# A change to a kernel

A Trainium2 kernel in raw Bass. Each change is traced through the code before it is run; then its result is given, and at the end why.

## The inputs

From the reference program:

~~~python
kernel_name = 'mk_decoder_postln_d1_seqx_r8_986c12'
~~~

The reference program's inputs, by name, type and shape:

~~~text
x: float32 [8, 128, 512]
ctx_4096: float32 [8, 128, 512]
mask_BxSxS2_ff0: float32 [8, 128, 128]
L0_attn_w_qkv: float32 [1536, 512]
L0_attn_b_qkv: float32 [1536]
L0_attn_w_out: float32 [512, 512]
L0_attn_b_out: float32 [512]
L0_xattn_wq: float32 [512, 4096]
L0_xattn_wk: float32 [512, 1024]
L0_xattn_wv: float32 [512, 1024]
L0_xattn_wo: float32 [4096, 512]
L0_ffn_gate_w: float32 [512, 8]
L0_ffn_up_w: float32 [512, 1024]
L0_ffn_down_w: float32 [1024, 512]
L0_ffn_fc1_w: float32 [512, 256]
L0_ffn_fc2_w: float32 [256, 512]
L0_ffn_expert_w: float32 [256, 256]
L0_ffn_ln_gamma: float32 [512]
L0_ffn_ln_beta: float32 [512]
~~~

## The kernel

This version passes the check below. Parts that the changes do not touch are left out, as marked.

~~~python
from contextlib import ExitStack
import concourse.bass as bass
from concourse import mybir
F32 = mybir.dt.float32
F32R = mybir.dt.float32r
ALU = mybir.AluOpType
ACT = mybir.ActivationFunctionType
AX = mybir.AxisListType
P = 128
B = 8
S = 128
D = 512
# ... lines 13 to 16 left out
DH = D // HS
HG = 4
NG = 8
# ... lines 20 to 23 left out
def product(eng, out, stationary, moving, first, last):
    for n, (i, j) in enumerate(PASSES):
        mm = eng.matmul(out, stationary[i], moving[j], start=first and n == 0,
                        stop=last and n == len(PASSES) - 1)
    return mm
def wait(eng, sem, value):
    if value > 0:
        eng.wait_ge(sem, value)
def by_batch(t):
    return t.rearrange("p (b s) -> p b s", s=S)
class Chip:
    ALIGN = 32
    SMALL, VALUES, POOL = 29 * 1024, 32512, 32512 + 32 * 1024
# ... lines 37 to 40 left out
        self.psum = ctx.enter_context(nc.psum_tensor("banks", [P, 8, D], F32))
    def sem(self, name):
        return self.ctx.enter_context(self.nc.semaphore(name))
# ... lines 44 to 55 left out
    def bank(self, i):
        return self.psum[:, i, :]
class Rows:
    def __init__(self, chip, name, x, ident, power, xT, bank):
        sem = lambda s: chip.sem(f"{name}_{s}")
        self.x, self.ident, self.power, self.xT, self.bank = x, ident, power, xT, bank
# ... lines 62 to 64 left out
        self.s_row, self.s_tp, self.s_hi, self.s_lo = sem("row"), sem("tp"), sem("hi"), sem("lo")
# ... lines 66 to 79 left out
    def transpose(self, eng, b):
        eng.wait_ge(self.s_row, b + 1)
        wait(eng, self.s_lo, b)
        for c in range(C):
            mm = eng.transpose(self.bank[:, c * S:(c + 1) * S], self.x[:, b, c * P:(c + 1) * P], self.ident)
# ... lines 85 to 96 left out
        sem = lambda s: chip.sem(f"{name}_{s}")
        self.stage = stage
        self.s_piece = [sem(f"piece{i}") for i in range(self.SLOTS)]
        self.s_hi, self.s_lo = sem("hi"), sem("lo")
# ... lines 101 to 120 left out
        sem = lambda name: chip.sem("heads_" + name)
# ... lines 122 to 147 left out
class ProjectSelf:
# ... lines 149 to 151 left out
    VALUES = AHEAD + C
# ... lines 153 to 163 left out
        sem = lambda name: chip.sem("A_" + name)
# ... lines 165 to 167 left out
        self.xT = [chip.pool(f"A_xT{i}", 72 + 16 * i, [P, C, NT], F32R) for i in range(2)]
# ... lines 169 to 179 left out
        self.s_bias, self.s_hi, self.s_lo, self.s_acc = sem("bias"), sem("hi"), sem("lo"), sem("acc")
# ... lines 181 to 247 left out
    def chunk(self, eng, i, c):
# ... lines 249 to 257 left out
        mm = product(eng, self.acc[i % len(self.acc)], st, mv, c == 0, c == C - 1)
        if c == C - 1:
            mm.then_inc(self.s_acc, 1)
    def first_tiles(self, eng):
        for c in range(C):
# ... lines 263 to 268 left out
            for i, acc in enumerate(self.acc):
                eng.matmul(acc, self.weights(0, c, 0)[:, i * P:(i + 1) * P], x[1], start=False, stop=False)
                mm = eng.matmul(acc, self.weights(0, c, 1)[:, i * P:(i + 1) * P], x[0], start=False, stop=c == C - 1)
# ... lines 272 to 314 left out
        hi, lo = (self.tiles[i % self.heads.RING][:, j, :] for j in range(2))
# ... lines 316 to 338 left out
class AttendSelf:
    LT, LV, TURNED = 3, 8, 6
    NS = B * NG
    PAIR = NG // 2
# ... lines 343 to 351 left out
        sem = lambda name: chip.sem("B_" + name)
        pool = lambda name, kb, shape, dt=F32: chip.pool("B_" + name, kb, shape, dt)
        self.before, self.heads, self.v, self.x1, self.cT, self.trig = before, heads, v, x1, cT, trig
        self.rows, self.ring, self.kv_d, self.dram = rows, ring, kv_d, dram
# ... lines 356 to 372 left out
        self.pj = [chip.bank(6), chip.bank(7)]
        self.s_pj, self.s_cos, self.s_sin, self.s_sum = sem("pj"), sem("cos"), sem("sin"), sem("sum")
# ... lines 375 to 377 left out
        self.s_tp, self.s_turned, self.s_pv = sem("tp"), [sem("turned0"), sem("turned1")], sem("pv")
        self.s_ohi, self.s_olo, self.s_y, self.s_z = sem("ohi"), sem("olo"), sem("y"), sem("z")
        self.s_bout, self.s_x, self.s_xadd = sem("bout"), [sem(f"x{b}") for b in range(B)], sem("xadd")
# ... lines 381 to 396 left out
    def sync(self, eng):
        loaded = Ring.SLOTS
        sources = self.sources()
        for n in range(self.STEPS):
# ... lines 401 to 406 left out
            if n < self.NS and n % NG == 1:
                eng.dma_start(self.x1[:, n // NG, :], self.dram["x_nat"][:, n // NG, :]).then_inc(self.s_x[n // NG], 16)
            if n == 1:
                eng.wait_ge(self.before.s_vlo, self.before.QK)
# ... lines 411 to 428 left out
            if n == self.NS + 1:
                eng.wait_ge(self.s_sc, self.NS)
# ... lines 431 to 435 left out
            if n == self.NS + 4:
                eng.wait_ge(self.s_pv, self.NS // 2)
# ... lines 438 to 446 left out
    def gpsimd(self, eng, n):
# ... lines 448 to 452 left out
        if n % NG == 5:
# ... lines 454 to 456 left out
            eng.wait_ge(self.s_x[b], 16)
            eng.tensor_tensor(self.x1[:, b, :], self.x1[:, b, :], self.bout[:, :], ALU.add).then_inc(self.s_xadd, 1)
        j = self.tile("k", n, 1)
        if j is not None:
            eng.wait_ge(self.s_cos, j + 1)
            eng.wait_ge(self.s_sin, j + 1)
            wait(eng, self.s_kout[j % 2], 16 * (j // 2))
            t1, t2 = self.t1[j % 2][:, :], self.t2[j % 2][:, :]
            eng.tensor_tensor(self.k_out[j % 2][:, :, :], by_batch(t1), by_batch(t2), ALU.add).then_inc(self.s_sum, 1)
# ... lines 466 to 483 left out
    def scalar_pieces(self, eng, n):
        for i in self.splits(n):
# ... lines 486 to 488 left out
            elif kind == "v":
                eng.wait_ge(self.before.s_acc, self.before.QK)
                wait(eng, self.s_pj, 16 * (j // C))
            self.ring.hi(eng, i, self.target(i)[0])
    def copy_turned(self, eng, m):
        eng.wait_ge(self.s_tp, m + 1)
# ... lines 495 to 500 left out
    def value_hi(self, eng, j):
        eng.wait_ge(self.s_pj, self.FILL.index(("v", j)) + 1)
        wait(eng, self.s_vout[j % 2], 16 * (j // 2))
        eng.activation(self.v_out[:, j % 2, :, 0, :], by_batch(self.pj[1]), ACT.Copy).then_inc(self.s_vhi, 1)
# ... lines 505 to 526 left out
    def scalar_end(self, eng):
        self.value_hi(eng, len(self.FILL) // 2 - 1)
        self.copy_turned(eng, self.NS - 2)
# ... lines 530 to 538 left out
    def project(self, eng, f, part):
        kind, i = self.FILL[f]
        out = self.pj[f % 2]
        if part == 0:
            if f == 1:
                eng.wait_ge(self.before.s_val, len(self.before.order))
            elif f > 1:
                eng.wait_ge(self.s_sin if kind == "k" else self.s_vlo, i)
            if kind == "k" and i < 2:
                eng.wait_ge(self.before.s_lo, self.before.CONTEXT + C * (i + 1))
            if kind == "k":
                eng.wait_ge(self.ring.s_lo, self.piece_at["k", i // 2] + 1)
        for c in range(2 * part, 2 * part + 2):
# ... lines 552 to 554 left out
            else:
                if i % B == 0:
                    eng.wait_ge(self.ring.s_lo, self.piece_at["v", i // B * C + c] + 1)
                st = [t[:, c, i % B * S:(i % B + 1) * S] for t in self.cT]
                mv = [t[:, c, :] for t in self.wv]
            mm = product(eng, out, st, mv, c == 0, c == C - 1)
        if part == 1:
            mm.then_inc(self.s_pj, 1)
    def scores(self, eng, n):
        G = n % NG
        if n == 0:
            eng.wait_ge(self.before.s_ident, 32)
# ... lines 567 to 570 left out
        for i in range(2):
            j = 2 * (G % self.PAIR) + i
            mm = eng.matmul(self.sc[n % 2][:, 2 * S * i:2 * S * (i + 1)], self.heads.q[G // self.PAIR][:, j, :],
                            self.heads.k[G // self.PAIR][:, j, :], start=True, stop=True)
        mm.then_inc(self.s_sc, 1)
    def transpose(self, eng, m):
        eng.wait_ge(self.s_norm, m + 1)
        wait(eng, self.s_turned[(m - 1) % 2], (m + 1) // 2)
        for h in range(HG):
            mm = eng.transpose(self.tp[:, h * S:(h + 1) * S], self.prob[:, m % 4, h * S:(h + 1) * S], self.before.ident)
        mm.then_inc(self.s_tp, 1)
    def weigh(self, eng, k):
# ... lines 583 to 585 left out
        if k == 0:
            eng.wait_ge(self.before.s_pad, 1)
        if c == 0:
            eng.wait_ge(self.before.s_val, self.before.QK + b + 1)
            wait(eng, self.s_olo, b - 1)
        for second in range(2):
            for q in range(HG):
                head = 2 * q + second
                at = VW // HS * 2 * (4 * c + q) + DH * second
                mm = eng.matmul(self.ov[b % 2][32 * q:32 * q + 32, c * S:(c + 1) * S], self.v[:, b, at:at + 2 * DH],
                                self.pT[:, (2 * k + head // HG) % self.TURNED, head % HG * S:(head % HG + 1) * S],
                                start=second == 0, stop=second == 1)
        mm.then_inc(self.s_pv, 1)
    def close(self, eng, b, chunks):
        if 0 in chunks:
# ... lines 601 to 603 left out
            wait(eng, self.rows.s_lo, b)
            if b == 0:
                eng.wait_ge(self.ring.s_lo, self.piece_at["o", C - 1] + 1)
        for c in chunks:
            mm = product(eng, self.yb, [t[:, c, :] for t in self.oT], [t[:, c, :] for t in self.wout], c == 0, c == C - 1)
        if C - 1 in chunks:
            mm.then_inc(self.s_y, 1)
# ... lines 611 to 628 left out
    def tensor_end(self, eng):
        self.transpose(eng, self.NS - 3)
        for k in range(2):
            self.weigh(eng, self.NS // 2 - 4 + k)
        self.transpose(eng, self.NS - 2)
        self.cross.project(eng, 0, (0, 1))
        self.transpose(eng, self.NS - 1)
        self.weigh(eng, self.NS // 2 - 2)
        self.cross.project(eng, 0, (2, 3))
        self.turn(eng, B - 2)
        self.weigh(eng, self.NS // 2 - 1)
# ... lines 640 to 645 left out
    def minima(self, eng, n):
# ... lines 647 to 649 left out
        wait(eng, self.s_tp, n - 3)
        wait(eng, self.s_exp, n - 3)
        eng.memset(self.carrier[:, n:n + 1], 0.0)
        for h in range(HG):
            last = eng.tensor_tensor_reduce(
                self.prob[:, n % 4, h * S:(h + 1) * S], self.sc[n % 2][:, h * S:(h + 1) * S],
                self.heads.causal, 1.0, 3e38, ALU.add, ALU.min, self.top[:, n % 4, h:h + 1])
# ... lines 657 to 661 left out
    def copy_odd(self, eng, m):
        eng.wait_ge(self.s_tp, m + 1)
        wait(eng, self.s_pv, (m - self.TURNED) // 2 + 1)
        eng.tensor_copy(self.pT[:, m % self.TURNED, :], self.tp).then_inc(self.s_turned[1], 1)
    def output_lo(self, eng, b):
        eng.wait_ge(self.s_ohi, b + 1)
        eng.tensor_tensor(self.oT[1][:, :, :], self.ov[b % 2].rearrange("p (c s) -> p c s", c=C),
                          self.oT[0][:, :, :].bitcast(F32), ALU.subtract).then_inc(self.s_olo, 1)
    def value_lo(self, eng, j):
        eng.wait_ge(self.s_vhi, j + 1)
        eng.tensor_tensor(self.v_out[:, j % 2, :, 1, :], by_batch(self.pj[1]),
                          self.v_out[:, j % 2, :, 0, :].bitcast(F32), ALU.subtract).then_inc(self.s_vlo, 1)
    def add_row(self, eng, b):
# ... lines 675 to 677 left out
        eng.tensor_tensor(row, self.yb, row, ALU.add).then_inc(self.s_z, 1)
        eng.wait_ge(self.s_z, b + 1)
        self.rows.statistics(eng, b)
    def vector(self, eng, n):
# ... lines 682 to 697 left out
        if j is not None:
            eng.wait_ge(self.s_pj, self.FILL.index(("k", j)) + 1)
            wait(eng, self.s_sum, j - 1)
            if j == 1:
                eng.wait_ge(self.before.s_vlo, self.before.QK)
            eng.tensor_tensor(by_batch(self.t1[j % 2][:, :]), by_batch(self.pj[0]), cos, ALU.mult).then_inc(self.s_cos, 1)
        j = self.tile("k", n, 1)
        if j is not None:
            t2, bank = self.t2[j % 2], self.pj[0]
            eng.tensor_tensor(by_batch(t2[0:64, :]), by_batch(bank[64:128, :]), sin[0:64], ALU.mult)
            eng.tensor_tensor(by_batch(t2[64:128, :]), by_batch(bank[0:64, :]), sin[64:128], ALU.mult).then_inc(self.s_sin, 1)
# ... lines 709 to 714 left out
    def vector_end(self, eng):
        self.inverse(eng, self.NS - 1)
        self.copy_odd(eng, self.NS - 3)
        self.value_lo(eng, len(self.FILL) // 2 - 1)
        self.rows.normalise(eng, B - 2)
        self.copy_odd(eng, self.NS - 1)
# ... lines 721 to 730 left out
class AttendCross:
    Q = HG
    NS = NG * B
# ... lines 734 to 737 left out
    STEPS = NS + 3
    SLOTS = 5
    PLAIN = 2 * 2 * HG
    AT = 7
# ... lines 742 to 747 left out
    def __init__(self, chip, before, x1, trig, rows, ring, first, kv_d, dram):
        sem = lambda name: chip.sem("C_" + name)
        pool = lambda name, kb, shape, dt=F32: chip.pool("C_" + name, kb, shape, dt)
        self.before, self.x1, self.trig, self.rows, self.ring, self.first = before, x1, trig, rows, ring, first
        self.kv_d, self.dram, self.after = kv_d, dram, None
        self.w = [[pool(f"w{j}{lo}", (120, 124, 32, 128)[j] + 2 * lo, [P, D], F32R) for lo in range(2)] for j in range(self.Q)]
        self.wo = [[[pool(f"wo{i}{j}{lo}", (0, 56)[i] + 4 * j + 2 * lo, [P, D], F32R) for lo in range(2)]
                    for j in range(self.Q)] for i in range(2)]
        self.kv = [pool(f"kv{i}", 44 + 1.5 * i, [P, KV], F32R) for i in range(self.SLOTS)]
        self.q = [pool(f"q{i}", (104, 112, 88)[i], [P, self.Q, HALF]) for i in range(3)]
# ... lines 758 to 760 left out
        self.T_sums = {i: pool(f"T_sum{i}", kb, [P, 2, 2, HALF]) for i, kb in ((1, 16), (2, 24), (4, 36))}
        self.T_sums[3] = chip.at("C_T_sum3", Chip.VALUES, [P, B, 2, C, S], F32)
        self.p1, self.e, self.p5, self.h = (pool(n, 136 + 2 * i, [P, D]) for i, n in enumerate(("p1", "e", "p5", "h")))
        self.x22, self.x12 = ([pool(f"{n}{c}", kb + 2 * c, [P, D]) for c in range(2)] for n, kb in (("x22", 136), ("x12", 140)))
        self.prob = pool("prob", 132, [P, 2, D])
        self.o = [pool(f"o{lo}", 52 + 2 * lo, [P, D], F32R) for lo in range(2)]
        self.pT = [pool(f"pT{lo}", 72 + 2 * lo, [P, D], F32R) for lo in range(2)]
        self.mask = pool("mask", 76, [P, B, S])
        self.t2, self.t1 = pool("t2", 80, [P, 2, D]), pool("t1", 84, [P, 2, D])
        self.carrier = chip.small("C_carrier", [P, 1])
# ... lines 771 to 783 stand in the diff
        self.s_tp, self.s_phi, self.s_plo, self.s_pv = sem("tp"), sem("phi"), sem("plo"), sem("pv")
        self.s_ohi, self.s_olo, self.s_y, self.s_add = sem("ohi"), sem("olo"), sem("y"), sem("add")
    def live(self, n, lag=0):
        return 0 <= n - lag < self.NS
    def pair(self, r):
        return divmod(r - self.PLAIN, 4)
    def query(self, r):
        half, j = r // self.Q, r % self.Q
        if r >= self.PLAIN:
            k, i = self.pair(r)
            half, j = 2 * (k // 2 + 2) + i // 2, 2 * (k % 2) + i % 2
        return by_batch(self.q[half % 3][:, j, :])
    def tiles(self, n):
        if n < self.Q:
            return (n + self.PRE,)
        if n < 2 * self.Q:
            return (2 * n, 2 * n + 1)
        return (n + 6,) if self.PLAIN <= n + 6 < self.TILES else ()
    def preparing(self, n):
        k, phase = divmod(n - self.AT + 4, 4)
        return (k, phase) if 0 <= k < self.PAIRS else (None, 0)
    def multiplying(self, n):
        k, phase = divmod(n - self.AT, 4)
# ... lines 807 to 826 left out
    def T_part(self, i, lo, c):
        if i == 3:
            return self.rows.xT[:, 4:8, lo, c, :]
        return by_batch(self.T[i][:, lo, c, :])
    def T_sum(self, i, c):
        return self.T_sums[3][:, 4:8, 1, c, :] if i == 3 else by_batch(self.T_sums[i][:, 1, c, :])
# ... lines 833 to 835 left out
    def done_at(self, i):
# ... lines 837 to 839 left out
        return self.AT - 4 + 4 * k + j
# ... lines 841 to 846 left out
    def sync(self, eng, after):
        eng.wait_ge(self.before.s_pj, len(self.before.FILL))
        for i in range(2):
            eng.wait_ge(self.before.s_kout[i], 16 * B)
            eng.wait_ge(self.before.s_vout[i], 16 * B)
        loaded = self.EARLY
        for n in range(self.NS):
            if self.SLOTS <= n + 3 < self.NS:
# ... lines 855 to 866 left out
    def exponentials(self, eng, n):
        if self.live(n):
            eng.wait_ge(self.s_top, n + 1)
            wait(eng, self.s_rden, n - 1)
            for h in range(self.Q):
# ... lines 872 to 875 left out
    def scalar_turned(self, eng, n):
        if n == 2:
            self.exponentials(eng, 1)
        if self.live(n, 2):
            eng.wait_ge(self.s_tp, n - 1)
            wait(eng, self.s_pv, n - 2)
            eng.activation(self.pT[0][:, :], self.tp, ACT.Copy).then_inc(self.s_phi, 1)
# ... lines 883 to 888 stand in the diff
            eng.activation(self.o[0][:, :], self.ov, ACT.Copy).then_inc(self.s_ohi, 1)
        if n == 0:
            self.negate_mask(eng)
        if n != 1:
            self.exponentials(eng, n)
# ... lines 894 to 900 stand in the diff
            if kind == "wq":
                eng.wait_ge(self.s_pj, i - self.Q + 1)
            else:
                wait(eng, self.s_y, B * (g - 1))
            self.piece_hi(eng, i)
    def blocks_hi(self, eng, n):
        k, phase = self.preparing(n)
        if k is not None and phase == 2:
            eng.wait_ge(self.s_pj, self.PLAIN if k else self.PLAIN - 3)
# ... lines 910 to 918 left out
        if k is not None and phase == 3:
# ... lines 920 to 922 left out
            eng.wait_ge(self.s_pj, self.PLAIN if k else self.PLAIN - 2)
            b, at = self.staged(k, 1)
            eng.activation(self.block(k, 6, 0), b[:, 256:512].rearrange("p (c n) -> p c n", c=2), ACT.Copy)\
               .then_inc(self.ring.s_hi, 1)
    def sum_hi(self, eng, k, i):
# ... lines 928 to 934 stand in the diff
    def copy_products(self, eng, n):
        k, phase = self.multiplying(n)
        if k is None:
            return
        if phase == 0:
            eng.wait_ge(self.s_st, 7 * k + 1)
            wait(eng, self.s_u, 3 * (k - 1) + 1)
            if k == 0:
                eng.wait_ge(self.s_t, self.T_RAW[3, 1])
            eng.activation(self.p1[:, :], self.alpha, ACT.Copy).then_inc(self.s_p1, 1)
        if phase == 2:
            eng.wait_ge(self.s_st, 7 * k + 5)
            if k > 0:
# ... lines 948 to 964 stand in the diff
    def transpose(self, eng, n):
        if self.live(n, 2):
            eng.wait_ge(self.s_norm, n - 1)
            wait(eng, self.s_phi, n - 2)
            wait(eng, self.s_plo, n - 2)
            for h in range(self.Q):
                mm = eng.transpose(self.tp[:, h * S:(h + 1) * S], self.prob[:, n % 2, h * S:(h + 1) * S],
                                   self.before.before.ident)
            mm.then_inc(self.s_tp, 1)
    def scores(self, eng, n):
        if self.live(n):
            g, s = n // B, n % B
            if n == 0:
                eng.wait_ge(self.before.s_top, self.before.NS)
            if n % self.Q == 0:
                eng.wait_ge(self.s_sum, n + (6 if n >= self.PLAIN and s == 0 else 4))
# ... lines 981 to 984 left out
            for h in range(self.Q):
                mm = eng.matmul(self.sc[:, h * S:(h + 1) * S], self.q[(2 * g + s // 4) % 3][:, h, tok], keys, start=True, stop=True)
            mm.then_inc(self.s_sc, 1)
    def outputs(self, eng, n):
        if self.live(n, 3):
# ... lines 990 to 993 left out
            if m % B == 0:
                eng.wait_ge(self.ring.s_lo, self.first + self.ORDER.index(("wo", m // B, self.Q - 1)) + 1)
            for h in range(self.Q):
                mm = product(eng, self.yb, [t[:, h * S:(h + 1) * S] for t in self.o],
                             [t[:, :] for t in self.wo[m // B % 2][h]], h == 0, h == self.Q - 1)
            mm.then_inc(self.s_y, 1)
    def values(self, eng, n):
        if self.live(n, 2):
# ... lines 1002 to 1006 left out
            product(eng, self.ov, v, [t[:, :] for t in self.pT], True, True).then_inc(self.s_pv, 1)
    def queries(self, eng, n):
        if n < self.AT:
            self.project(eng, 2 * n + 2)
            self.project(eng, 2 * n + 3)
        k, phase = self.multiplying(n)
        if k is None:
            return
        x = lambda half, inner: [self.rows.xT[:, 4 * half:4 * half + 4, lo, 2 * inner:2 * inner + 2, :] for lo in range(2)]
        t = lambda i: [self.T[i][:, lo, :, :] for lo in range(2)]
        if phase == 0:
            wait(eng, self.s_e, k)
            self.block_product(eng, k, 0, self.alpha, x(0, 0), (True, True))
            self.rotated(eng, k - 1, 0)
            self.block_product(eng, k, 1, self.beta, x(0, 1), (True, True))
        if phase == 1:
            if k == 0:
                eng.wait_ge(self.s_Tlo, 4)
                eng.wait_ge(self.s_sin, self.PLAIN)
# ... lines 1026 to 1029 left out
        if phase == 2:
            if k == 0:
                eng.wait_ge(self.s_Tlo, 6)
# ... lines 1033 to 1035 left out
        if phase == 3:
            if k == 0:
                eng.wait_ge(self.s_Tlo, 8)
# ... lines 1039 to 1042 left out
    def rotated(self, eng, k, i):
        if k >= 0:
            eng.wait_ge(self.s_sin, self.PLAIN + 4 * k + i + 1)
    def block_product(self, eng, k, i, bank, moved, ends, chunks=(0, 1)):
        if i in (1, 6):
            eng.wait_ge(self.ring.s_lo, self.staged(k, i == 6)[1] + 1)
        else:
            eng.wait_ge(self.s_block, 5 * k + max(i, 1))
        for c in chunks:
            mv = [t[:, c, :] if len(t.shape) == 3 else t[:, :, c, :] for t in moved]
            mm = product(eng, bank, [self.block(k, i, lo)[:, c, :] for lo in range(2)], mv, ends[0] and c == 0,
                         ends[1] and c == 1)
        if 1 in chunks:
            mm.then_inc(self.s_st, 1)
    def tensor_first(self, eng, n):
        if n == 0:
            self.project(eng, self.PRE)
        self.project(eng, n + self.PRE + 1, range(2))
        self.transpose(eng, n)
        self.project(eng, n + self.PRE + 1, range(2, C))
        self.scores(eng, n)
# ... lines 1064 to 1070 stand in the diff
            eng.wait_ge(self.s_pj, r + 1)
        else:
            self.tile_from_products(eng, r)
        wait(eng, self.s_sum, r - 1)
        self.times_cos(eng, r, self.source(r))
# ... lines 1076 to 1078 left out
    def times_cos(self, eng, r, src):
        cos = self.trig[:, 0, :].unsqueeze(1).broadcast_to([P, 4, S])
        eng.tensor_tensor(by_batch(self.t1[:, r % 2, :]), by_batch(src), cos, ALU.mult).then_inc(self.s_cos, 1)
    def times_sin(self, eng, r, src):
        t2, sin = self.t2[:, r % 2, :], self.trig[:, 1, :].unsqueeze(1).broadcast_to([P, 4, S])
        eng.tensor_tensor(by_batch(t2[0:64, :]), by_batch(src[64:128, :]), sin[0:64], ALU.mult)
        eng.tensor_tensor(by_batch(t2[64:128, :]), by_batch(src[0:64, :]), sin[64:128], ALU.mult).then_inc(self.s_sin, 1)
    def add_products(self, eng, n):
# ... lines 1087 to 1089 left out
        if phase == 1:
# ... lines 1091 to 1094 left out
            eng.tensor_tensor(self.e[:, :], self.alpha, self.p1[:, :], ALU.add).then_inc(self.s_e, 1)
        if phase == 2:
            eng.wait_ge(self.s_e, k + 1)
            eng.wait_ge(self.s_st, 7 * k + 4)
            eng.tensor_tensor(self.p5[:, :], self.delta, self.e[:, :], ALU.add).then_inc(self.s_p5, 1)
    def tile_from_products(self, eng, r):
# ... lines 1101 to 1107 left out
        elif i == 1:
            eng.wait_ge(self.s_h1, k + 1)
        else:
            eng.wait_ge(self.s_p5, k + 1)
        bank = (self.beta, self.gamma, self.delta)[i]
# ... lines 1113 to 1152 stand in the diff
                eng.wait_ge(self.s_negated, 1)
                eng.wait_ge(self.before.s_kout[1], 16 * B)
            eng.wait_ge(self.s_sc, n + 1)
            wait(eng, self.s_tp, n - 1)
            wait(eng, self.s_exp, n - 1)
            eng.memset(self.carrier[:, :], 0.0)
            for h in range(self.Q):
                last = eng.tensor_tensor_reduce(
                    self.prob[:, n % 2, h * S:(h + 1) * S], self.sc[:, h * S:(h + 1) * S],
                    self.mask[:, n % B, :], 1.0, 3.4e38, ALU.add, ALU.min, self.top[:, n % 2, h:h + 1])
            last.then_inc(self.s_top, 1)
    def inverse(self, eng, m):
        if 0 <= m < self.NS:
# ... lines 1166 to 1168 left out
    def turned_lo(self, eng, m):
        if 0 <= m < self.NS:
            eng.wait_ge(self.s_phi, m + 1)
            eng.tensor_tensor(self.pT[1][:, :], self.tp, self.pT[0][:, :].bitcast(F32),
                              ALU.subtract).then_inc(self.s_plo, 1)
    def output_lo(self, eng, m):
        if 0 <= m < self.NS:
            eng.wait_ge(self.s_ohi, m + 1)
            eng.tensor_tensor(self.o[1][:, :], self.ov, self.o[0][:, :].bitcast(F32), ALU.subtract).then_inc(self.s_olo, 1)
    def vector_first(self, eng, n):
        if n < 2:
            self.rotate(eng, n + self.PRE)
        self.inverse(eng, n - 1)
        self.turned_lo(eng, n - 2)
        self.minima(eng, n)
        self.output_lo(eng, n - 2)
        if n == 2:
# ... lines 1186 to 1191 stand in the diff
        self.inverse(eng, n - 1)
        self.turned_lo(eng, n - 2)
        if tiles:
            self.times_sin(eng, tiles[0], self.source(tiles[0]))
        self.minima(eng, n)
        if self.live(n, 3):
            m = n - 3
            eng.wait_ge(self.s_y, m + 1)
            row = self.x1[:, m % B, :]
            eng.tensor_tensor(row, self.yb, row, ALU.add).then_inc(self.s_add, 1)
        self.output_lo(eng, n - 2)
# ... lines 1203 to 1208 stand in the diff
    def tile_sum(self, eng, r):
        eng.wait_ge(self.s_cos, r + 1)
        eng.wait_ge(self.s_sin, r + 1)
        if r == 2 * self.Q:
            for i in range(2):
                eng.wait_ge(self.before.s_vout[i], 16 * B)
        t1, t2 = self.t1[:, r % 2, :], self.t2[:, r % 2, :]
        eng.tensor_tensor(self.query(r), by_batch(t1), by_batch(t2), ALU.add).then_inc(self.s_sum, 1)
    def gpsimd(self, eng, n):
        if self.live(n, 1):
            eng.wait_ge(self.s_rden, n)
            e = self.prob[:, (n - 1) % 2, :].rearrange("p (h s) -> p h s", h=self.Q)
            eng.tensor_tensor(e, e, self.rden[:, (n - 1) % 2, :].unsqueeze(2).broadcast_to([P, self.Q, S]),
# ... lines 1222 to 1227 stand in the diff
            eng.wait_ge(self.s_p7, k + 1)
            eng.tensor_tensor(self.e[:, :], self.e[:, :], self.h[:, :], ALU.add).then_inc(self.s_h1, 1)
            eng.wait_ge(self.s_h1, k + 1)
            eng.tensor_tensor(self.h[:, :], self.h[:, :], self.p5[:, :], ALU.add).then_inc(self.s_h2, 1)
        self.blocks_lo(eng, n)
        for m in (1, 2) if n == 2 else (n,):
# ... lines 1234 to 1239 stand in the diff
            return
        a, b = self.staged(k, 0)[0], self.staged(k, 1)[0]
        S2, S1, S3, S4 = (self.raw_block(k, i) for i in range(2, 6))
        if phase == 1:
            wait(eng, self.s_st, 7 * (k - 1) + 2)
            if k == 0:
                for i in range(2):
                    eng.wait_ge(self.before.s_kout[i], 16 * B)
            else:
                eng.wait_ge(self.s_pj, self.PLAIN)
            self.wait_staged(eng, k)
            eng.tensor_tensor(S1, b[:, 0:256], b[:, 256:512], ALU.add).then_inc(self.s_raw, 1)
            eng.wait_ge(self.s_raw, 4 * k + 1)
            eng.tensor_tensor(S2, S1, a[:, 0:256], ALU.subtract).then_inc(self.s_raw, 1)
            eng.tensor_tensor(S3, a[:, 0:256], b[:, 0:256], ALU.subtract).then_inc(self.s_raw, 1)
            eng.wait_ge(self.s_raw, 4 * k + 2)
            eng.tensor_tensor(S4, a[:, 256:512], S2, ALU.subtract).then_inc(self.s_raw, 1)
# ... lines 1257 to 1268 left out
    def block_lo(self, eng, k, i, src):
        hi = self.block(k, i, 0).rearrange("p c n -> p (c n)")
        lo = self.block(k, i, 1).rearrange("p c n -> p (c n)")
        eng.tensor_tensor(lo, src, hi.bitcast(F32), ALU.subtract).then_inc(self.ring.s_lo if i in (1, 6) else self.s_block, 1)
class FeedForward:
    M, L, E = 8, 2, 8
# ... lines 1275 to 1285 left out
    def __init__(self, chip, before, x1, rows, ring, first, power, zg, dram):
        sem = lambda name: chip.sem("D_" + name)
        pool = lambda name, kb, shape, dt=F32: chip.pool("D_" + name, kb, shape, dt)
        self.before, self.x2, self.rows, self.ring, self.first = before, x1, rows, ring, first
# ... lines 1290 to 1305 left out
        self.late = [chip.bank(6), chip.bank(7)]
        self.acc = [chip.bank(0), chip.bank(1), chip.bank(6)]
        self.dn, self.rt = [chip.bank(2), chip.bank(5)], chip.bank(3)
        self.gt, self.tg = [chip.bank(4), chip.bank(3)], chip.bank(5)
# ... lines 1310 to 1326 left out
    def bank(self, i):
        return self.late[i] if i < self.L else self.acc[(i - self.L) % len(self.acc)]
# ... lines 1329 to 1331 left out
    def frees_slot_at(self, n):
        if n < Ring.SLOTS:
            return self.before.done_at(self.before.PIECES - Ring.SLOTS + n)
# ... lines 1335 to 1339 left out
    def sync(self, eng):
        for n in range(self.DOWN, len(self.PIECES)):
            self.load_piece(eng, n)
            if n == self.DOWN:
                eng.wait_ge(self.before.s_sum, self.before.TILES)
# ... lines 1345 to 1350 left out
    def piece_hi(self, eng, n):
        kind, j = self.PIECES[n]
        if kind == "up" and j in (5, 7):
            eng.wait_ge(self.before.s_y, self.before.NS - B)
        elif kind != "down":
            eng.wait_ge(self.before.s_st, 7 * self.before.PAIRS)
        if kind == "down":
            eng.wait_ge(self.before.s_pv if j < C else self.before.s_y, self.before.NS)
        self.ring.hi(eng, self.first + n, self.w[kind, j][0][:, :])
    def relu(self, eng, i):
# ... lines 1361 to 1363 left out
        eng.activation(self.pos[:, r % 2, :], self.bank(i), ACT.Relu).then_inc(self.s_pos, 1)
    def tile_hi(self, eng, i):
# ... lines 1366 to 1371 left out
        else:
            eng.wait_ge(self.s_acc, i + 1)
            eng.activation(hi, self.bank(i), ACT.Copy).then_inc(self.s_thi, 1)
# ... lines 1375 to 1390 left out
    def scalar_ahead(self, eng, n):
        if self.TAKE <= n < self.TAKE + B:
            self.rows.hi(eng, n - self.TAKE)
        for i in self.SPLIT.get(n, ()):
# ... lines 1395 to 1401 left out
    def scalar(self, eng):
        begun = self.before.STEPS
# ... lines 1404 to 1422 left out
    def tile(self, eng, i):
        kind, m, h = self.tiles[i]
        if i < self.L:
            eng.wait_ge(self.before.s_sin, self.before.TILES - 1 + i)
        elif i < self.L + 2:
            eng.wait_ge(self.before.s_top, self.before.NS)
# ... lines 1429 to 1435 left out
        eng.wait_ge(self.ring.s_lo, self.first + needs[kind])
        if (kind, m) == ("up", 0):
            eng.wait_ge(self.rows.s_lo, 4 * h + 4)
        whole = lambda *piece: [t[:, :] for t in self.w[piece]]
        if kind == "lat":
            for e in range(self.L):
                mm = product(eng, self.bank(i), [t[:, e * 256 + m * P:e * 256 + (m + 1) * P] for t in whole("exp", 0)],
                             whole("fc2", e), e == 0, e == self.L - 1)
        else:
            for c in range(C):
# ... lines 1446 to 1449 left out
                mm = product(eng, self.bank(i), st, [self.rows.xT[:, 4 * h:4 * h + 4, lo, c, :] for lo in range(2)],
                             c == 0, c == C - 1)
        mm.then_inc(self.s_acc, 1)
# ... lines 1453 to 1469 left out
    def gates(self, eng):
        eng.wait_ge(self.s_glo, 1)
        eng.wait_ge(self.rows.s_lo, B)
        eng.wait_ge(self.before.s_add, self.before.NS)
        eng.wait_ge(self.before.s_olo, self.before.NS)
        for h in range(2):
            for c in range(C):
                x = [self.rows.xT[:, 4 * h:4 * h + 4, lo, c, :] for lo in range(2)]
                eng.matmul(self.gt[h][0:2 * self.E, :], self.ghl[:, c, :], x[0], start=c == 0, stop=False)
                mm = eng.matmul(self.gt[h][0:self.E, :], self.ghl[:, c, 0:self.E], x[1], start=False, stop=c == C - 1)
            mm.then_inc(self.s_gt, 1)
    def turn_gates(self, eng):
        eng.wait_ge(self.s_gcopy, 2)
        eng.wait_ge(self.s_fold, 1)
        for b in range(B):
            mm = eng.matmul(self.tg[:, b * self.E:(b + 1) * self.E], self.gT[0:2 * self.E, b // 4, b % 4 * S:(b % 4 + 1) * S],
                            self.fold[0:2 * self.E, :], start=True, stop=True)
        mm.then_inc(self.s_tg, 1)
    def tensor_rows(self, eng, b):
# ... lines 1489 to 1491 left out
        for l in range(self.L):
            mm = product(eng, self.rt, [t[:, here] for t in self.hT[self.M + l]], [t[:, :] for t in self.wlat[l]],
                         l == 0, l == self.L - 1)
        mm.then_inc(self.s_rt, 1)
# ... lines 1496 to 1498 left out
        for m in range(self.M):
            if h == 0:
                eng.wait_ge(self.ring.s_lo, self.first + self.DOWN + m + 1)
            eng.wait_ge(self.s_tlo, self.number["up", m, h] + 1)
            mm = product(eng, self.dn[b % 2], [t[:, here] for t in self.hT[m]], [t[:, :] for t in self.w["down", m]],
                         m == 0, m == self.M - 1)
        mm.then_inc(self.s_dn, 1)
    def tensor(self, eng):
        begun = self.before.STEPS
# ... lines 1508 to 1520 left out
    def square(self, eng, i):
# ... lines 1522 to 1526 left out
        eng.tensor_tensor(self.sq[:, r % 2, :], self.bank(i), self.pos[:, r % 2, :], ALU.mult).then_inc(self.s_sq, 1)
    def tile_lo(self, eng, i):
        hi, lo = self.dest(i)
        eng.wait_ge(self.s_thi, i + 1)
        src = self.sq[:, self.rank(i) % 2, :] if self.is_up(i) else self.bank(i)
        eng.tensor_tensor(lo, src, hi.bitcast(F32), ALU.subtract).then_inc(self.s_tlo, 1)
# ... lines 1533 to 1539 left out
    def mean_and_variance(self, eng, z, count):
# ... lines 1541 to 1545 left out
        eng.tensor_scalar(var, var, EPS, None, ALU.add).then_inc(self.s_var, 1)
    def routes(self, eng):
# ... lines 1548 to 1554 left out
        eng.tensor_tensor(self.route[:, :], self.best[:, :, 0], self.best[:, :, 1], ALU.add).then_inc(self.s_route, 1)
    def vector_rows(self, eng, b):
# ... lines 1557 to 1560 left out
        eng.tensor_tensor(z, self.dn[b % 2], self.routed[:, :], ALU.add).then_inc(self.s_z, 1)
# ... lines 1562 to 1564 left out
        eng.scalar_tensor_tensor(out=zg, in0=z, scalar=self.moments[:, 0:1], in1=gamma,
                                 op0=ALU.subtract, op1=ALU.mult).then_inc(self.s_gamma, 1)
# ... lines 1567 to 1569 left out
        eng.scalar_tensor_tensor(out=row, in0=zg, scalar=self.rstd[:, 0:1], in1=row,
                                 op0=ALU.mult, op1=ALU.add).then_inc(self.s_res, 1)
# ... lines 1572 to 1574 left out
        eng.tensor_scalar(row, row, self.moments[:, 0:1], self.rstd[:, 0:1], ALU.subtract, ALU.mult).then_inc(self.s_ln2, 1)
# ... lines 1576 to 1578 left out
    def vector_between(self, eng, n):
        if self.STATS <= n < self.STATS + B:
            eng.wait_ge(self.before.s_add, n - 2)
# ... lines 1582 to 1587 left out
    def vector(self, eng):
        begun = self.before.STEPS
        for k in range(self.MT - (begun - self.FIRST)):
            self.vector_ahead(eng, begun + k)
            self.vector_tile(eng, self.L + begun - self.FIRST + k)
            if k == 4:
                eng.wait_ge(self.s_ghi, 1)
                eng.tensor_tensor(self.ghl[:, :, self.E:2 * self.E], self.gate[:, :].rearrange("p (c e) -> p c e", c=C),
                                  self.ghl[:, :, 0:self.E].bitcast(F32), ALU.subtract).then_inc(self.s_glo, 1)
                ident = self.rows.ident[0:2 * self.E, 0:2 * self.E]
                eng.tensor_tensor(self.fold[0:2 * self.E, :], ident[:, 0:self.E], ident[:, self.E:2 * self.E],
                                  ALU.add).then_inc(self.s_fold, 1)
# ... lines 1600 to 1609 left out
        hi, lo = self.w[self.PIECES[n]]
# ... lines 1611 to 1631 left out
def decoder_layer(nc, x_nat, xT0, ctxT, mask, wqkvT, bqk, bv, woutT, bout, wq, wk, wv, wo, gate, up, down, fc1, fc2,
# ... lines 1633 to 1636 left out
    with ExitStack() as ctx:
        chip = Chip(nc, ctx)
# ... lines 1639 to 1645 left out
        xT = chip.at("xT", Chip.VALUES, [P, B, 2, C, S], F32R)
# ... lines 1647 to 1651 left out
        rows = [Rows(chip, "first", x1, ident, power, xT, chip.bank(5)),
                Rows(chip, "second", x1, ident, power, xT, chip.bank(7))]
# ... lines 1654 to 1732 left out
    return alibi, trig, np.eye(P, dtype=np.float32)
# ... lines 1734 to 1738 left out
    rows = lambda w: w.reshape(-1, P, w.shape[1]).transpose(1, 0, 2)
# ... lines 1740 to 1776 left out
~~~

## The check

Each version is built for the chip and then run in the instruction-level simulator with its race detector on. The run must end, and the outputs must be finite and agree with the reference within bounds. A version can fail by a data race, a semaphore race, a deadlock, NaN or inf, wrong values, a read of memory that it has not written, or a refusal by the build. The simulator fills memory that was never written with NaN and refuses most reads of bytes that still belong to an earlier tile.

## Change 1, to the kernel above

~~~diff
--- before.py
+++ after.py
@@ -771,13 +771,14 @@
         self.top = chip.small("C_top", [P, 2, self.Q])
         self.total, self.rden = chip.small("C_total", [P, 2, self.Q]), chip.small("C_rden", [P, 2, self.Q])
         self.sc, self.tp, self.ov, self.yb = chip.bank(0), chip.bank(2), chip.bank(3), chip.bank(4)
-        self.pj = [chip.bank(6), chip.bank(7)]
+        self.pj = [chip.bank(6), chip.bank(7), chip.bank(1), chip.bank(5)]
         self.alpha, self.beta, self.gamma, self.delta = (chip.bank(i) for i in (1, 5, 6, 7))
         self.s_mask, self.s_kv = sem("mask"), [sem(f"kv{i}") for i in range(self.SLOTS)]
         self.s_st, self.s_p1, self.s_e, self.s_p5, self.s_p7 = sem("st"), sem("p1"), sem("e"), sem("p5"), sem("p7")
         self.s_u, self.s_h1, self.s_h2 = sem("u"), sem("h1"), sem("h2")
         self.s_raw, self.s_bhi, self.s_block = sem("raw"), sem("bhi"), sem("block")
         self.s_x, self.s_t, self.s_Thi, self.s_Tlo = sem("x"), sem("t"), sem("Thi"), sem("Tlo")
+        self.s_parts = sem("parts")
         self.s_pj, self.s_cos, self.s_sin, self.s_sum = sem("pj"), sem("cos"), sem("sin"), sem("sum")
         self.s_sc, self.s_negated, self.s_top, self.s_exp = sem("sc"), sem("negated"), sem("top"), sem("exp")
         self.s_rden, self.s_norm = sem("rden"), sem("norm")
@@ -883,6 +884,8 @@
     def scalar(self, eng, n):
         if n == 2:
             self.pieces_hi(eng, 1)
+        if n == self.AT + 1:
+            self.copy_products(eng, self.AT)
         if self.live(n, 2):
             eng.wait_ge(self.s_pv, n - 1)
             wait(eng, self.s_y, n - 2)
@@ -894,7 +897,8 @@
             self.pieces_hi(eng, n)
         self.blocks_hi(eng, n)
         self.T_hi(eng, n)
-        self.copy_products(eng, n)
+        if n != self.AT:
+            self.copy_products(eng, n)
     def pieces_hi(self, eng, n):
         for i in self.splits(n):
             kind, g, j = self.ORDER[i]
@@ -928,7 +932,8 @@
         eng.wait_ge(self.s_raw, 4 * k + (2, 1, 3, 4)[i - 2])
         eng.activation(self.block(k, i, 0), self.raw_block(k, i).rearrange("p (c n) -> p c n", c=2), ACT.Copy).then_inc(self.s_bhi, 1)
     def T_hi(self, eng, n):
-        for i in {6: (1, 2), 7: (3, 4)}.get(n, ()):
+        if n in self.HI_AT:
+            i = self.HI[self.HI_AT.index(n)]
             for c in range(2):
                 eng.wait_ge(self.s_t, self.T_RAW[i, c])
                 eng.activation(self.T_part(i, 0, c), self.T_sum(i, c), ACT.Copy).then_inc(self.s_Thi, 1)
@@ -948,17 +953,19 @@
                 eng.wait_ge(self.s_cos, self.PLAIN + 4 * k)
                 eng.wait_ge(self.s_sin, self.PLAIN + 4 * k)
             eng.activation(self.h[:, :], self.gamma, ACT.Copy).then_inc(self.s_p7, 1)
+    def pj_of(self, r):
+        return self.pj[r % 2 if r < 2 * self.Q else r % 4]
     def project(self, eng, r, chunks=range(C)):
         g, j, half = r // (2 * self.Q), r % self.Q, r // self.Q % 2
         if 0 in chunks:
             eng.wait_ge(self.ring.s_lo, self.first + 2 * self.Q * g + j + 1)
             if r < 2:
                 eng.wait_ge(self.before.s_vlo if r else self.before.s_sin, len(self.before.FILL) // 2)
-            wait(eng, self.s_sin, r - 1)
+            wait(eng, self.s_sin, r - 1 if r < 2 * self.Q + 2 else r - 3)
             if r % self.Q == 0 and g == 0:
                 eng.wait_ge(self.rows.s_lo, 4 * half + 4)
         for c in chunks:
-            mm = product(eng, self.pj[r % 2], [t[:, c * P:(c + 1) * P] for t in self.w[j]],
+            mm = product(eng, self.pj_of(r), [t[:, c * P:(c + 1) * P] for t in self.w[j]],
                          [self.rows.xT[:, 4 * half:4 * half + 4, lo, c, :] for lo in range(2)], c == 0, c == C - 1)
         if C - 1 in chunks:
             mm.then_inc(self.s_pj, 1)
@@ -1064,7 +1071,7 @@
         self.values(eng, n)
     def source(self, r):
         if r < self.PLAIN:
-            return self.pj[r % 2]
+            return self.pj_of(r)
         return (self.beta, self.gamma, self.delta, self.h[:, :])[self.pair(r)[1]]
     def rotate_first(self, eng, r):
         if r < self.PLAIN:
@@ -1113,40 +1120,37 @@
         eng.tensor_tensor(bank, bank, (self.p1, self.e, self.p5)[i][:, :], ALU.add)\
            .then_inc(self.s_u, 1)
         eng.wait_ge(self.s_u, 3 * k + i + 1)
+    HI, HI_AT = (1, 2, 4, 3), (5, 6, 7, 8)
     T_RAW = {(1, 0): 1, (1, 1): 2, (2, 0): 3, (2, 1): 4, (4, 0): 5, (4, 1): 6, (3, 0): 7, (3, 1): 8}
+    def part(self, half, lo, c):
+        return self.rows.xT[:, 4 * half:4 * half + 4, lo, c, :].bitcast(F32)
     def token_sums(self, eng, n):
-        part = lambda half, lo, c: self.rows.xT[:, 4 * half:4 * half + 4, lo, c, :].bitcast(F32)
-        raw = self.T_sum
+        raw, x12, x22 = self.T_sum, [by_batch(t[:, :]) for t in self.x12], [by_batch(t[:, :]) for t in self.x22]
         for c in range(2):
             if n == 3:
-                eng.tensor_tensor(raw(1, c), part(0, 0, c), part(0, 1, c), ALU.add).then_inc(self.s_x, 1)
-                if c == 0:
-                    eng.wait_ge(self.before.s_tp, self.before.NS)
-                eng.tensor_tensor(by_batch(self.x12[c][:, :]), part(1, 0, c), part(1, 1, c), ALU.add).then_inc(self.s_x, 1)
+                eng.tensor_tensor(raw(1, c), self.part(0, 0, c), self.part(0, 1, c), ALU.add).then_inc(self.s_x, 1)
             if n == 4:
-                eng.wait_ge(self.s_x, 4)
-                eng.tensor_tensor(raw(1, c), by_batch(self.x12[c][:, :]), raw(1, c), ALU.subtract).then_inc(self.s_t, 1)
-                eng.tensor_tensor(by_batch(self.x22[c][:, :]), part(1, 0, 2 + c), part(1, 1, 2 + c), ALU.add)\
-                   .then_inc(self.s_x, 1)
+                eng.wait_ge(self.s_x, c + 1)
+                eng.wait_ge(self.s_parts, c + 1)
+                eng.tensor_tensor(raw(1, c), x12[c], raw(1, c), ALU.subtract).then_inc(self.s_t, 1)
             if n == 5:
-                eng.wait_ge(self.s_x, 6)
-                eng.wait_ge(self.s_t, 2)
-                eng.tensor_tensor(raw(2, c), by_batch(self.x22[c][:, :]), raw(1, c), ALU.subtract).then_inc(self.s_t, 1)
-                eng.tensor_tensor(raw(4, c), part(0, 0, 2 + c), part(0, 1, 2 + c), ALU.add).then_inc(self.s_x, 1)
+                eng.wait_ge(self.s_t, c + 1)
+                eng.wait_ge(self.s_parts, c + 3)
+                eng.tensor_tensor(raw(2, c), x22[c], raw(1, c), ALU.subtract).then_inc(self.s_t, 1)
             if n == 6:
-                eng.wait_ge(self.s_x, 8)
-                eng.wait_ge(self.s_t, 4)
+                eng.wait_ge(self.s_t, c + 3)
+                eng.wait_ge(self.s_parts, c + 5)
                 eng.tensor_tensor(raw(4, c), raw(4, c), raw(2, c), ALU.subtract).then_inc(self.s_t, 1)
             if n == 7:
                 eng.wait_ge(self.s_pj, self.PLAIN)
-                eng.tensor_tensor(raw(3, c), by_batch(self.x22[c][:, :]), by_batch(self.x12[c][:, :]), ALU.subtract)\
-                   .then_inc(self.s_t, 1)
-        for i in {7: (1, 2), 8: (3, 4)}.get(n, ()):
-            for c in range(2):
-                eng.wait_ge(self.s_Thi, 2 * i - 1 + c)
-                eng.wait_ge(self.s_t, 6)
-                eng.tensor_tensor(self.T_part(i, 1, c), raw(i, c), self.T_part(i, 0, c).bitcast(F32), ALU.subtract)\
-                   .then_inc(self.s_Tlo, 1)
+                eng.wait_ge(self.s_parts, c + 3)
+                eng.tensor_tensor(raw(3, c), x22[c], x12[c], ALU.subtract).then_inc(self.s_t, 1)
+    def token_lo(self, eng, i):
+        for c in range(2):
+            eng.wait_ge(self.s_Thi, 2 * self.HI.index(i) + 1 + c)
+            eng.wait_ge(self.s_t, {1: 4, 2: 6, 3: 8, 4: 6}[i])
+            eng.tensor_tensor(self.T_part(i, 1, c), self.T_sum(i, c), self.T_part(i, 0, c).bitcast(F32), ALU.subtract)\
+               .then_inc(self.s_Tlo, 1)
     def minima(self, eng, n):
         if self.live(n):
             if n == 0:
@@ -1186,6 +1190,10 @@
             self.rotate(eng, n + self.PRE)
     def vector(self, eng, n):
         tiles = self.tiles(n)
+        if n == self.AT + 1:
+            self.token_lo(eng, 2)
+        if n == self.AT + 2:
+            self.token_lo(eng, 3)
         self.add_products(eng, n - 1)
         if tiles:
             self.rotate_first(eng, tiles[0])
@@ -1203,6 +1211,10 @@
         for r in tiles[1:]:
             self.rotate(eng, r)
         self.token_sums(eng, n)
+        if n == self.AT:
+            self.token_lo(eng, 1)
+        if n == self.AT + 2:
+            self.token_lo(eng, 4)
     def piece_lo(self, eng, i):
         hi, lo = self.target(i)
         self.ring.lo(eng, self.first + i, hi, lo)
@@ -1222,6 +1234,7 @@
                               ALU.mult).then_inc(self.s_norm, 1)
         for r in self.tiles(n):
             self.tile_sum(eng, r)
+        self.token_parts(eng, n)
         k, phase = self.multiplying(n - 1)
         if k is not None and phase == 2:
             eng.wait_ge(self.s_p5, k + 1)
@@ -1234,6 +1247,20 @@
             if n != 1:
                 for i in self.splits(m):
                     self.piece_lo(eng, i)
+    def token_parts(self, eng, n):
+        if n == 3:
+            eng.wait_ge(self.rows.s_lo, B)
+            eng.wait_ge(self.before.s_tp, self.before.NS)
+        for c in range(2):
+            if n == 3:
+                eng.tensor_tensor(by_batch(self.x12[c][:, :]), self.part(1, 0, c), self.part(1, 1, c), ALU.add)\
+                   .then_inc(self.s_parts, 1)
+            if n == 4:
+                eng.tensor_tensor(by_batch(self.x22[c][:, :]), self.part(1, 0, 2 + c), self.part(1, 1, 2 + c), ALU.add)\
+                   .then_inc(self.s_parts, 1)
+            if n == 5:
+                eng.tensor_tensor(self.T_sum(4, c), self.part(0, 0, 2 + c), self.part(0, 1, 2 + c), ALU.add)\
+                   .then_inc(self.s_parts, 1)
     def blocks_lo(self, eng, n):
         k, phase = self.preparing(n)
         if k is None:
~~~

### Trace

1. The diff, in order:
   - `pj` grows to four banks: 6, 7, 1, 5. A semaphore `parts` is added.
   - `copy_products(AT)` moves on ScalarE from n=7 to early n=8.
   - `T_hi` takes one index per step, from `HI`/`HI_AT`.
   - `pj_of` picks the bank. `project` waits `s_sin` at r-3 from r=10 on, and `source` uses `pj_of`.
   - `token_sums` loses its adds to `token_parts` on GpSimd. The lo parts move to `token_lo`, called at vector n=7, 8, 9.
   - `vector` and `gpsimd` gain these calls.

2. The bank index. `PLAIN = 2 * 2 * HG` is 16. `r % 2 if r < 2 * self.Q else r % 4` gives r=0..7 on banks 6 and 7. Then r=8,9 take 6,7; r=10,11 take 1,5; r=12,13 take 6,7; r=14,15 take 1,5.

3. Is each bank free of its earlier tile when `project` writes? For r=8 and 9 the wait is r-1 = 7 and 8, and the earlier tiles 6 and 7 raise `s_sin` to exactly those counts. For r=12 the wait is 9, which tile 8 gives; for r=15 it is 12, which tile 11 gives. `times_sin` follows `times_cos` on one vector queue and carries `s_sin`. Reuse among projections closes.

4. First use of bank 1 is r=10, in `queries` at n=4 (2n+2). TensorE `scores` at n=0 waited `self.before.s_top` to NS, so the previous stage's score minima have been read. Some of the remaining earlier owners of banks 1 and 5 are in lines left out; no fault follows from what is printed.

5. GpSimd operands. `token_parts` adds parts of `rows.xT` into `x12`, `x22` and `T_sum(4, c)`. All are SBUF, so the PSUM ban in the Trainium skill is not touched. At n=3 it waits `self.rows.s_lo` to B and `s_tp` to NS. The latter is the wait that stood before the old `x12` write, so it was carried over to the new engine.

6. Counts of the token sums.
   - n=3: vector raises `s_x` to 2; GpSimd raises `s_parts` to 2 (x12).
   - n=4: vector waits `s_x` c+1 and `s_parts` c+1, raising `s_t` to 2; GpSimd writes x22, taking parts to 4.
   - n=5: waits `s_t` c+1 and parts c+3, so `s_t` reaches 4; GpSimd writes T_sum(4), taking parts to 6.
   - n=6: waits `s_t` c+3 and parts c+5, so `s_t` reaches 6.
   - n=7: `s_t` reaches 8.
   
   These match `T_RAW`, whose last entry is (3,1): 8. Each subtraction has a producer wait.

7. Counts of hi and lo. `T_hi` emits 1, 2, 4, 3 at n=5, 6, 7, 8. `token_lo(3)` waits `2 * 3 + 1 + c` = 7 and 8, which the n=8 ScalarE trip gives. `token_lo(4)` waits 5 and 6. Lo order is 1, 2, 3, 4, so TensorE waits of `s_Tlo` 4, 6, 8 at n=8, 9, 10 mean T1 and T2, then T3, then T4. `token_lo(1)` overwrites raw(1) only after `s_t` 4, past its last reader. This closes.

8. Does moving `copy_products(7)` make a cycle? At n=8 ScalarE waits `s_st` 1 from TensorE's first block product and `s_t` 8 from the end of vector n=7. That vector trip needs `s_pj` 16, produced at TensorE n=6, and `s_Thi` 2 from ScalarE n=5. Vector n=9 needs `s_Thi` 8 from ScalarE n=8. No ring appears in the printed lines.
   The p1 write at 136 KiB lies over x22[0]; `s_t` 8 puts it after all x22 readers.

9. Banks 1 and 5 have a second use: `self.alpha, self.beta` are `chip.bank(1)`, `chip.bank(5)`. Who reads the last plain tiles there? `project(14)` and `project(15)` run at n=6. Vector `tiles(7)` is `(2 * n, 2 * n + 1)` = (14, 15). At vector n=7 the order is `rotate_first(14)`, inverse, `turned_lo(5)`, `times_sin(14)` from bank 1, `minima(7)`, the x1 add, `output_lo(5)`, and then `rotate(15)`, reading bank 5.

10. When does TensorE next write those banks? `multiplying(7)` is (0, 0), so `queries(7)` goes to phase 0:
    - `wait(eng, self.s_e, k)` with k=0 emits nothing.
    - `block_product(eng, k, 0, self.alpha, ...)` waits `s_block` at 5·0 + max(0,1) = 1, then writes bank 1 with a starting matmul.
    - `self.rotated(eng, k - 1, 0)` has k=-1 and emits nothing.
    - `block_product(eng, k, 1, self.beta, ...)` waits `ring.s_lo` and writes bank 5.
    
    The wait `eng.wait_ge(self.s_sin, self.PLAIN)` stands only in phase 1, n=8. It was enough while plain tiles lived in banks 6 and 7 only.

11. Does another wait imply `s_sin` 15 and 16 before phase 0?
    - `s_block` 1 and the staged `ring.s_lo`: preparation for k=0 covers n=3..6, so these lo blocks should come from GpSimd by n=6. `blocks_lo` follows that trip's `tile_sum`, at best tile 13, hence `s_sin` 14. The exact lines 1257 to 1268 are left out.
    - `transpose(7)` waits `s_norm` 6, from GpSimd n=6.
    - `scores(7)`: 7 % 4 is not 0, so no `s_sum` wait; at n=4 that wait is only 8.
    - `values(7)` consumes pT for m=5. The lo half comes from `turned_lo(5)`, which precedes `times_sin(14)` on the vector queue.
    - `outputs(7)` handles m=4; its lo half and preceding add come from vector n=6.
    
    None reaches `times_sin(14)`, still less `rotate(15)`, which sits behind `minima(7)`, itself waiting for TensorE's score product 8. Nothing printed orders the reads before the writes.

12. What that means on the chip. The Trainium skill's PSUM page says that a TensorE write and a VectorE read on one bank and quadrant at once raise `PSUM_COLLISION`, and that the hardware does not arbitrate. The engine overview says the engines run in parallel and synchronise only through semaphores. The products fill all partitions, so quadrants coincide.

13. Weighing. Sum counts, hi/lo order and the projection bank rotation hold, and no cycle or new unwritten read showed. The unordered pair is TensorE writing alpha and beta at n=7 against VectorE reading tiles 14 and 15 from banks 1 and 5. A race detector should meet it before any wrong value reaches an output. Some doubt remains because the main tensor order and the lo-block lines are left out. The forecast is a data race on PSUM.

Verdict before the run: it fails with a data race (chance of passing: 14 in 100).

### Result

The version failed with a data race.

~~~text
PsumBankConflict: PSUM bank conflict (core 0): PE WRITE(banks) and the earlier DVE READ(banks) both use PSUM bank 1, partitions 0-31, and nothing orders them: the earlier instruction is DVE instruction #982 and engine PE is only synchronized with DVE instructions through #980.
Prior Instruction I-10300 : DVE TensorTensor out=[dt.float32@C_t2_181_set+65536:[[1024, 64], [1, 512]]] in=[dt.float32@banks_set+512:[[4096, 64], [1, 512]], dt.float32@trig_51_set+32896:[[512, 64], [0, 4], [1, 128]]] op=AluOpType.mult  update:S[C_sin]++1
Current Instruction I-5543 :  PE Matmult wait:S[C_block]>=1 out=[dt.float32@banks_set+512:[[4096, 128], [1, 512]]] in=[dt.float32r@xT_56_set:[[8192, 128], [1024, 4], [1, 128]], dt.float32r@C_block0_136_set:[[512, 128], [1, 128]]] start_tensor_calc=True stop_tensor_calc=False tile_size=(128, 128) tile_position=(0, 0) 
~~~

## Trying a fix

Steps 9 to 11 found this. The message's PE write to bank 1 behind `C_block` is the first `alpha` product; DVE #982 is tile 14's second `times_sin` instruction, past the synchronised #980. Bank 5 has the same slip. Each opening product needs its tile's `s_sin` count: 15 for `alpha`, 16 for `beta`.

~~~diff
--- before.py
+++ after.py
@@ -1024,6 +1024,10 @@
         if phase == 0:
             wait(eng, self.s_e, k)
+            if k == 0:
+                eng.wait_ge(self.s_sin, self.PLAIN - 1)
             self.block_product(eng, k, 0, self.alpha, x(0, 0), (True, True))
             self.rotated(eng, k - 1, 0)
+            if k == 0:
+                eng.wait_ge(self.s_sin, self.PLAIN)
             self.block_product(eng, k, 1, self.beta, x(0, 1), (True, True))
         if phase == 1:
~~~

The counts 15 and 16 cover the last reads of tiles 14 and 15. The new risk is a deadlock, as `rotate(15)` stands behind `minima(7)` and `output_lo(5)`. The passing kernel's `project(15)` already waited for `s_sin` 14 at n=6, behind the like calls, so `queries` likely follows `scores`, `outputs` and `values`. A later race on the earlier `T_hi` write of index 1 could still be hidden. Chance of passing: 84 in 100.

The patched version passed the check.

The run confirms that the two waits close the pairs on banks 1 and 5 and that no deadlock follows; the patched version was not run on a chip. The order of the calls in a TensorE trip was inferred, because the lines that give it are left out. The patch cures the fault with the exact counts, and gives up starting the first `alpha` and `beta` products before tiles 14 and 15 are rotated. Phase 1's wait for `s_sin` 16 is now redundant. The two waits were tested only together.

## Why change 1 failed

The deciding rule is in the Trainium skill's PSUM page: two engines that share a bank and quadrant must be ordered. Before the change every plain tile lived in banks 6 and 7, so nothing read banks 1 and 5 as plain tiles, and phase 1's wait for 16 was enough. By that page an overlap on a chip raises `PSUM_COLLISION` and gives wrong data, so harm is real, though timing there is not run.

The trace in hindsight. Steps 9 to 11 decided it, and they hold. Step 1 overstates one point, since the `raw(1, c)` add at n=3 stays in `token_sums`, as step 6 counts it. The message shows the bank 1 pair; the bank 5 pair with tile 15 follows from the code alone.

Steps 4 and 11 rested partly on left-out lines: some of the earlier owners of banks 1 and 5, and the lo-block waits. The patched version still uses banks 1 and 5 from tile 10 and keeps the moved `copy_products`, so in the simulator the doubts of steps 4 and 8 are settled.

To carry over. When a change gives a rotating buffer further PSUM banks that a later phase owns under another name, find the last tile placed in each and check that the later phase's first write is ordered after that tile's last read, by a wait of its own or by one that already implies it.
